# Graph attention network: one ELU attention layer, three attention and feed-forward layers

A Trainium2 kernel in raw Bass, and a series of changes to it. Each change is traced through the code, then its result is given.

The kernel handles 128 graphs in 32 groups of `T = 4`. Each group first passes four fill stages (`early`, `middle`, `late`, `end`) that compute an attention layer with ELU and residual in `elu_r`. It then runs as three units, one per layer, and a step `s` overlaps units `s - 2` to `s + 3` with whichever fill stages `stage_of` assigns to it. The sync queue moves all tiles between DRAM scratch and the chip, PE does the matrix products, ACT the exponentials and normalisations, DVE the reductions, and Pool the inverse roots, masks and final affine on `xo`. Order between engines comes from semaphores, most of which rise a fixed number of times (16 for a DMA) per unit or group and are compared with `st.nth` or `st.nth0`, inside an unrolled prologue, a two-trip loop of 24 steps and an unrolled tail.

## The inputs

The reference program's inputs, by name, type and shape:

~~~text
x: float32 [128, 128, 256]
adj: int32 [128, 128, 128]
L0_gnn_W_fc: float32 [32, 256]
L0_gnn_W_attn: float32 [1, 64]
L1_gnn_attn_w: float32 [3, 512]
L1_gnn_attn_b: float32 [3]
L1_gnn_W1: float32 [3, 256, 1024]
L1_gnn_b1: float32 [3, 1024]
L1_gnn_W2: float32 [3, 1024, 256]
L1_gnn_b2: float32 [3, 256]
L1_gnn_g1: float32 [3, 256]
L1_gnn_beta1: float32 [3, 256]
L1_gnn_g2: float32 [3, 256]
L1_gnn_beta2: float32 [3, 256]
~~~

## The kernel

This version passes the check below. Parts that the changes do not touch are left out, as marked.

~~~python
from contextlib import ExitStack
import concourse.bass as bass
from concourse import mybir
ALU = mybir.AluOpType
ACT = mybir.ActivationFunctionType
AX = mybir.AxisListType.X
F32 = mybir.dt.float32
F32R = mybir.dt.float32r
BF16 = mybir.dt.bfloat16
I32 = mybir.dt.int32
P = 128
T = 4
EPS = 1e-5
SLOPE = 0.2
BIG = 2.0 ** 100
class Step:
    def __init__(self, s, off=0, off0=0):
        self.s, self.off, self.off0 = s, off, off0
    def nth(self, unit, per=1, j=None):
        return unit * per + (per if j is None else j) + self.off * per
    def nth0(self, group, per=1, j=None):
        return group * per + (per if j is None else j) + self.off0 * per
def build(nc, x, adj, w_fc, w_attn0, attn_w, attn_b, w1, b1, w2, b2, g1, beta1, g2, beta2, out):
    B, N, D = x.shape
    L = w1.shape[0]
    F = w1.shape[2]
    O = w_fc.shape[0]
    K1 = D // P
    C = F // P
    G = B // T
    CH = 8
    PER = L * CH
    FILL = 7
    U = L * G
    assert N == P and K1 == 2 and C == 8 and L == 3 and G % CH == 0
    def layer(n):
        return n % PER // CH
    def group(n):
        return n // PER * CH + n % CH
    x_u = x.rearrange("(g t) n d -> g n t d", t=T)
    adj_u = adj.rearrange("(g t) n m -> g n t m", t=T)
    out_u = out.rearrange("(g t) n d -> g n t d", t=T)
    xs_u = nc.dram_tensor("x_scratch", (L * G, P, T, D), F32, kind="Internal").ap()
    r_u = nc.dram_tensor("r_scratch", (G, P, T, D), F32, kind="Internal").ap()
    m_u = nc.dram_tensor("m_scratch", (G, P, T, P // 2), I32, kind="Internal").ap()
    ctx = ExitStack()
    with ctx:
        def sb(name, shape, dt=F32):
            return ctx.enter_context(nc.sbuf_tensor(name, shape, dt))
        def sem(name):
            return ctx.enter_context(nc.semaphore(name))
# ... lines 52 to 123 left out
        HC = C // 2
        raw1 = [xb, [ub, vb]]
        raw2 = [hb, [xo, elu_r]]
        bank = [ctx.enter_context(nc.psum_tensor(f"bank{i}", [P, 512], F32)) for i in range(4)]
        ps_y = bank[2:4]
        turn = [0, 2, 3, 1, 2, 0, 3, 1]
        ps_s = ctx.enter_context(nc.psum_tensor("ps_s", [P, T * P], F32))
        ps_s0 = ctx.enter_context(nc.psum_tensor("ps_s0", [P, T * P], F32))
        ps_u = [ctx.enter_context(nc.psum_tensor(f"ps_u{i}", [P, 512], F32)) for i in range(2)]
# ... lines 133 to 202 left out
        elu_parts = sem("elu_parts")
        elu_sum = sem("elu_sum")
        x1_ready = sem("x1_ready")
        st3_ready = sem("st3_ready")
        mv3_ready = sem("mv3_ready")
        ve3_ready = sem("ve3_ready")
        rs3_ready = sem("rs3_ready")
        nm3_ready = sem("nm3_ready")
        x_made = sem("x_made")
        st4_ready = sem("st4_ready")
        mv4_ready = sem("mv4_ready")
        ve4_ready = sem("ve4_ready")
        rs4_ready = sem("rs4_ready")
        nm4_ready = sem("nm4_ready")
        h0_ready = sem("h0_ready")
        def live(u):
            return 0 <= u < U
        def early_step(v):
            return v - FILL if v < CH else 2 + L * (v - CH)
        stage_of = {early_step(v) + j: {} for v in range(G) for j in range(4)}
        for v in range(G):
            for j in range(4):
                stage_of[early_step(v) + j][j] = v
        def early(s):
            return stage_of.get(s, {}).get(0)
        def middle(s):
            return stage_of.get(s, {}).get(1)
        def late(s):
            return stage_of.get(s, {}).get(2)
        def end(s):
            return stage_of.get(s, {}).get(3)
        XO_IDLE = 5
        def ahead(v):
            return v > CH
        def only_middle(s):
            return middle(s) is not None and early(s) is None and late(s) is None
        def residual_x(v):
            return xin[1] if v < CH else xin[0]
        def made(v):
            return xo if v < XO_IDLE else xin[1] if v < CH else h0[v % 2]
        def low_done(eng, st, s, c):
            eng.wait_ge(g_lo_ready, st.nth(s, C, c + 1))
        def pick(units, st, u):
            if isinstance(st.off, int):
                return units[u]
            return units[bass.ds(st.off0 + u, 1)].rearrange("o n t d -> (o n) t d")
        def steps(eng, body, rest, s_rest):
            for s in range(-FILL, PER):
                if s == s_rest:
                    rest()
                body(Step(s))
            n = G // CH - 2
            with eng.Fori(0, n) as i:
                i = nc.s_assert_within(i, 0, n - 1, skip_runtime_bounds_check_because="the loop ends before n")
                for s in range(PER, 2 * PER):
                    body(Step(s, i * PER, i * CH))
            for s in range(U - PER, U + 2):
                body(Step(s))
        def by_graph(eng, dst, src, other, op):
            for t in range(T):
                ins = eng.tensor_tensor(dst[:, t, :], src[:, t, :], other(t), op)
            return ins
        def affine(eng, st, u):
            l = layer(u)
            last = l == L - 1
            eng.wait_ge(z2_ready, st.nth(u))
            by_graph(eng, xo, xo, lambda t: g2_row[:, l, :], ALU.mult).then_inc(xo_scaled, 1)
            eng.wait_ge(xo_scaled, st.nth(u))
            by_graph(eng, xo, xo, lambda t: beta2_row[:, l, :], ALU.add).then_inc(xo_shifted if last else xo_ready, 1)
        def residual(eng, st, u):
            if layer(u) == L - 1:
                eng.wait_ge(xo_shifted, st.nth0(group(u)))
                eng.wait_ge(r_in, 16 * st.nth0(group(u)))
                by_graph(eng, xo, xo, lambda t: xin[1][:, t, :], ALU.add).then_inc(xo_ready, 1)
        block = ctx.enter_context(nc.Block())
        @block.sync
        def _(sp):
            def spread(v):
                return v.partition_broadcast(P)
# ... lines 282 to 290 left out
            def raw_weights(l):
                if l >= 2:
                    sp.wait_ge(w_hi_ready, 2 * K1 * (l - 1))
                    sp.wait_ge(w_ready, 2 * K1 * (l - 1))
                    sp.wait_ge(b1_ps, l - 1)
                for k in range(K1):
                    sp.dma_start(raw1[l % 2][k].rearrange("p t d -> p (t d)"),
                                 w1[l, k * P:(k + 1) * P, :]).then_inc(w_in[l], 16)
                    sp.dma_start(raw2[l % 2][k][:, :, :], w2[l].rearrange("(c p) d -> p c d", p=P)[
                        :, k * HC:(k + 1) * HC, :]).then_inc(w_in[l], 16)
            def rest():
                raw_weights(2)
                sp.wait_ge(w_ready, 2 * K1 * 2)
                sp.wait_ge(w_hi_ready, 2 * K1 * 2)
                sp.dma_start(xo[:, 0:L, :], spread(b2)).then_inc(rows_in, 16)
                sp.dma_start(bb_row[:, :, :], spread(beta1)).then_inc(rows_in, 16)
                sp.dma_start(aw_row[:, :, :], spread(attn_w)).then_inc(rows_in, 16)
                sp.dma_start(ab_col[:, :], spread(attn_b)).then_inc(rows_in, 16)
                sp.dma_start(g1_row[:, :, :], spread(g1)).then_inc(rows_in, 16)
                sp.dma_start(g2_row[:, :, :], spread(g2)).then_inc(rows_in, 16)
                sp.dma_start(beta2_row[:, :, :], spread(beta2)).then_inc(rows_in, 16)
            raw_weights(0)
            raw_weights(1)
            def body(st):
                s = st.s
                v0, v1, v2, v3 = early(s), middle(s), late(s), end(s)
                if v3 is not None and v3 < CH:
                    sp.wait_ge(x1_ready, st.nth0(v3))
                    sp.dma_start(pick(r_u, st, v3), elu_r[:, :, :]).then_inc(r_out, 16)
                if v0 is not None and not ahead(v0):
                    if v0:
                        sp.wait_ge(h0_ready, st.nth0(v0 - 1))
                    sp.dma_start(xin[0][:, :, :], pick(x_u, st, v0)).then_inc(xin_in, 16)
                if v2 is not None and v2 <= XO_IDLE:
                    if v2:
                        sp.wait_ge(x1_ready, st.nth0(v2 - 1))
                    sp.dma_start(xin[1][:, :, :], pick(x_u, st, v2)).then_inc(xr_in, 16)
                if s == -3:
                    sp.wait_ge(w_hi_ready, 2 * K1 * L)
                    sp.wait_ge(w_ready, 2 * K1 * L)
                    sp.wait_ge(b1_ps, L)
                if live(s + 3):
                    if live(s + 2):
                        sp.wait_ge(scores_ready, st.nth(s + 2))
                    sp.dma_start(m1[(s + 3) % 2][:, :, :].bitcast(I32), pick(m_u, st, group(s + 3))).then_inc(m_in, 16)
                    if layer(s + 3) == 0 and (group(s + 3) < CH or group(s + 3) == G - 1):
                        sp.wait_ge(h_out, 16 * st.nth0(group(s + 3)))
                    if live(s + 1):
                        sp.wait_ge(u_done, st.nth(s + 1))
                    sp.dma_start(xb[(s + 3) % 2][:, :, :],
                                 pick(xs_u, st, layer(s + 3) * G + group(s + 3))).then_inc(x_in, 16)
                if live(s - 2):
                    if s >= PER and live(s + 4) and layer(s + 4) == 0 and group(s + 4) % CH == CH - 1:
                        sp.wait_ge(h_out, 16 * st.nth0(group(s + 4)))
                    sp.wait_ge(xo_ready, st.nth(s - 2))
                    l, g = layer(s - 2), group(s - 2)
                    dst = pick(out_u, st, g) if l == L - 1 else pick(xs_u, st, (l + 1) * G + g)
                    sp.dma_start(dst, xo[:, :, :]).then_inc(y_out, 16)
                if live(s - 1) and layer(s - 1) == L - 1:
                    sp.dma_start(xin[1][:, :, :], pick(r_u, st, group(s - 1))).then_inc(r_in, 16)
                if v0 is not None:
                    if v0:
                        sp.wait_ge(masks0_ready, st.nth0(v0 - 1))
                        sp.wait_ge(masks_sum, st.nth0(v0 - 1))
                    sp.dma_start(adj_i[:, :, :], pick(adj_u, st, v0)).then_inc(adj_in, 16)
                if v3 is not None:
                    sp.wait_ge(r_out, 16 * st.nth0(v3))
                    sp.wait_ge(m_out, 16 * st.nth0(v3))
                    sp.wait_ge(x_made, st.nth0(v3))
                    sp.dma_start(pick(xs_u, st, v3), made(v3)[:, :, :]).then_inc(h_out, 16)
                if v2 is not None and XO_IDLE < v2 < CH:
                    sp.wait_ge(h_out, 16 * st.nth0(v2 - 1))
                    sp.dma_start(xin[1][:, :, :], pick(x_u, st, v2)).then_inc(xr_in, 16)
                if v1 is not None:
                    sp.wait_ge(masks_ready, st.nth0(v1))
                    sp.dma_start(pick(m_u, st, v1), m_new[:, :, :].bitcast(I32)).then_inc(m_out, 16)
                if v2 is not None and v2 >= CH:
                    sp.wait_ge(x1_ready, st.nth0(v2))
                    sp.dma_start(pick(r_u, st, v2), elu_r[:, :, :]).then_inc(r_out, 16)
                v = early(s + 1)
                if v is not None and ahead(v):
                    sp.dma_start(xin[0][:, :, :], pick(x_u, st, v)).then_inc(xin_in, 16)
            steps(sp, body, rest, -FILL + 1)
            sp.wait_ge(y_out, 16 * U)
            sp.wait_ge(r_out, 16 * G)
            sp.wait_ge(h_out, 16 * G)
            sp.wait_ge(m_out, 16 * G)
        @block.tensor
        def _(pe):
# ... lines 380 to 384 left out
            def bias_shift(l):
                pe.wait_ge(w_in[l], 16 * 2 * K1)
                if l == 2:
                    pe.wait_ge(b1_ready, 1)
                for c in range(C):
                    for k in range(K1):
                        mm = pe.matmul(bank[0][:, l * C + c:l * C + c + 1],
                                       raw1[l % 2][k].rearrange("p t d -> p (t d)")[:, c * P:(c + 1) * P],
                                       beta1_col[:, l, k:k + 1], start=(k == 0), stop=(k == K1 - 1))
                mm.then_inc(b1_ps, 1)
# ... lines 395 to 397 left out
            def score_rows(scores, mask, dot, done):
                for t in range(T):
                    pe.matmul(scores[:, t * P:(t + 1) * P], dot[:, 1, t:t + 1].to_broadcast((P, P)), ident[:, :],
                              is_transpose=True, start=(t == 0), stop=True, skip_group_check=True)
                pe.matmul(scores[:, :], ident_b[:, :], mask.rearrange("p t m -> p (t m)"),
                          start=False, stop=True, skip_group_check=True).then_inc(done, 1)
            def turn_weights(dst, e, done):
                for t in range(T):
                    mm = pe.transpose(dst[:, t * P:(t + 1) * P], e[:, t, :], ident[:, :])
                mm.then_inc(done, 1)
            def aggregate(weights, rows, done):
                for t in range(T):
                    pe.matmul(ps_u[t // 2][:, t % 2 * D:(t % 2 + 1) * D], weights[:, t, :], rows[:, t, :],
                              start=True, stop=True).then_inc(done, 1)
            def body(st):
# ... lines 413 to 450 left out
                if live(s + 1):
                    pe.wait_ge(et_ready, st.nth(s + 1))
                    if late(s - 1) is not None:
                        pe.wait_ge(elu_sum, st.nth0(late(s - 1)))
                    if live(s):
                        pe.wait_ge(zt_lo_ready, st.nth(s))
# ... lines 457 to 485 left out
                if v2 is not None:
# ... lines 487 to 489 left out
                    elif late(s - 1) is not None:
                        pe.wait_ge(elu_sum, st.nth0(late(s - 1)))
                    aggregate(et0, h0[v2 % 2], agg0_done)
                second(2)
                if live(s + 2):
                    pe.wait_ge(e_ready, st.nth(s + 2))
                    turn_weights(ps_s, e1, et_ps)
                second(3)
            steps(pe, body, lambda: bias_shift(2), -FILL + 2)
        @block.scalar
        def _(act):
            def high_halves(l):
                act.wait_ge(w_in[l], 16 * 2 * K1)
                for k in range(K1):
                    act.activation(w1_hi[:, l, k, :], raw1[l % 2][k].rearrange("p t d -> p (t d)"), ACT.Copy,
                                   scale=g1_col[:, l, k:k + 1]).then_inc(w_hi_ready, 1)
                    act.activation(w2_hi[:, l, k * HC:(k + 1) * HC, :], raw2[l % 2][k][:, :, :],
                                   ACT.Copy).then_inc(w_hi_ready, 1)
# ... lines 508 to 512 left out
            def exps(e, scores, cols):
                for t in range(T):
                    src = scores[:, t * P:(t + 1) * P]
                    act.activation(e[:, t, :], src, ACT.Exp, bias=cols[:, 0, t:t + 1])
                    a = act.activation(src, src, ACT.Exp, bias=cols[:, 1, t:t + 1], scale=SLOPE)
                return a
            def normed(dst, src, rs, nm, function):
                for t in range(T):
                    a = act.activation(dst[:, t, :], src[:, t, :], function, bias=nm[:, t:t + 1], scale=rs[:, t:t + 1])
                return a
            def body(st):
                s = st.s
                v0, v1, v2, v3 = early(s), middle(s), late(s), end(s)
                def turned0():
                    if v2 is not None:
                        act.wait_ge(et0_ps, st.nth0(v2))
                        if v2:
                            act.wait_ge(agg0_done, st.nth0(v2 - 1, T))
                        act.activation(et0.rearrange("p t m -> p (t m)"), ps_s0[:, :], ACT.Copy).then_inc(et0_ready, 1)
                if live(s):
                    for c in range(C):
# ... lines 534 to 539 left out
                        if c == 1:
                            turned0()
                else:
                    turned0()
                if live(s + 1):
# ... lines 545 to 547 left out
                if live(s + 2):
                    act.wait_ge(cc_ready, st.nth(s + 2))
                    exps(e1, ps_s, cc).then_inc(e12_ready, 1)
                if v1 is not None:
                    act.wait_ge(cc0_ready, st.nth0(v1))
# ... lines 553 to 555 left out
                if v0 is not None:
                    act.wait_ge(nm4_ready, st.nth0(v0))
                    if v0 >= 2:
                        act.wait_ge(agg0_done, st.nth0(v0 - 2, T))
                    if v0 >= CH + 2:
                        act.wait_ge(h_out, 16 * st.nth0(v0 - 2))
                    normed(h0[v0 % 2], xin[0], rs4, nm4, ACT.Relu).then_inc(h0_ready, 1)
                if live(s - 1):
                    act.wait_ge(nm2_ready, st.nth(s - 1))
                    if live(s - 2):
                        act.wait_ge(y_out, 16 * st.nth(s - 2))
                    else:
                        act.wait_ge(h_out, 16 * XO_IDLE)
                    normed(xo, vb, rs2, nm2, ACT.Identity).then_inc(z2_ready, 1)
                if v3 is not None:
                    act.wait_ge(nm3_ready, st.nth0(v3))
                    normed(made(v3), elu_r, rs3, nm3, ACT.Relu).then_inc(x_made, 1)
                if v2 is not None:
                    act.wait_ge(rinv0_ready, st.nth0(v2))
                    if v2:
                        act.wait_ge(r_out, 16 * st.nth0(v2 - 1))
                        act.wait_ge(x_made, st.nth0(v2 - 1))
                    for t in range(T):
                        if t % 2 == 0:
                            act.wait_ge(agg0_done, st.nth0(v2, T, t + 2))
                        src = ps_u[t // 2][:, t % 2 * D:(t % 2 + 1) * D]
                        act.activation(elu_r[:, t, :], src, ACT.Relu, scale=rinv0[:, t:t + 1])
                        a = act.activation(src, src, ACT.Exp, scale=rinv0[:, t:t + 1])
                        if t % 2 == 1:
                            a.then_inc(elu_parts, 1)
                if live(s + 2):
                    act.wait_ge(et_ps, st.nth(s + 2))
                    if live(s + 1):
                        act.wait_ge(agg_done, st.nth(s + 1, T))
                    act.activation(et.rearrange("p t m -> p (t m)"), ps_s[:, :], ACT.Copy).then_inc(et_ready, 1)
            steps(act, body, lambda: high_halves(2), -FILL + 2)
        @block.vector
        def _(dve):
            done = [0]
            def link(ins):
                done[0] += 1
                ins.then_inc(pro, 1)
                dve.wait_ge(pro, done[0])
            link(dve.memset(neg_half[:, :], -0.5))
            dve.wait_ge(const_in, 16 * 5)
            dve.wait_ge(v_ps, 1)
            link(dve.tensor_copy(v_row.rearrange("p a d -> p (a d)"), ps_s[:, :]))
            def low_halves(l):
                dve.wait_ge(w_in[l], 16 * 2 * K1)
                for k in range(K1):
                    dve.wait_ge(w_hi_ready, 2 * (K1 * l + k) + 1)
                    dve.scalar_tensor_tensor(out=w1_lo[:, l, k, :], in0=raw1[l % 2][k].rearrange("p t d -> p (t d)"),
                                             scalar=g1_col[:, l, k:k + 1], in1=w1_hi[:, l, k, :].bitcast(F32),
                                             op0=ALU.mult, op1=ALU.subtract).then_inc(w_ready, 1)
                    dve.wait_ge(w_hi_ready, 2 * (K1 * l + k) + 2)
                    dve.tensor_tensor(w2_lo[:, l, k * HC:(k + 1) * HC, :], raw2[l % 2][k][:, :, :],
                                      w2_hi[:, l, k * HC:(k + 1) * HC, :].bitcast(F32),
                                      ALU.subtract).then_inc(w_ready, 1)
            def biases(l0, l1):
                dve.wait_ge(b1_ps, l1)
                dve.tensor_tensor(b1_eff[:, l0:l1, :].rearrange("p l c -> p (l c)"), bank[0][:, l0 * C:l1 * C],
                                  b1_col[:, l0:l1, :].rearrange("p l c -> p (l c)"), ALU.add).then_inc(b1_ready, 1)
            def rest():
                low_halves(2)
                biases(2, L)
                dve.wait_ge(rows_in, 16 * 7)
                link(dve.tensor_tensor(bb_row[:, :, :], bb_row[:, :, :], xo[:, 0:L, :], ALU.add))
            dve.wait_ge(ident_ready, 3)
            low_halves(0)
            low_halves(1)
            biases(0, 2)
            def branch_biases(nth, u, scores, sm, dot, cols, per_head, steps_sem, ready):
                dve.tensor_reduce(sm[:, 0, :], scores.rearrange("p (t m) -> p t m", t=T), AX, ALU.max)
                if per_head is None:
                    dve.tensor_copy(sm[:, 1, :], dot[:, 0, :]).then_inc(steps_sem, 1)
                else:
                    dve.tensor_scalar(sm[:, 1, :], dot[:, 0, :], per_head, None, ALU.add).then_inc(steps_sem, 1)
                dve.wait_ge(steps_sem, nth(u, 3, 1))
                dve.tensor_tensor(sm[:, 2, :], sm[:, 0, :], sm[:, 1, :], ALU.add).then_inc(steps_sem, 1)
                dve.wait_ge(steps_sem, nth(u, 3, 2))
                dve.scalar_tensor_tensor(out=sm[:, 3, :], in0=sm[:, 2, :], scalar=SLOPE, in1=sm[:, 2, :],
# ... lines 637 to 639 left out
                dve.scalar_tensor_tensor(out=cols[:, 1, :], in0=sm[:, 1, :], scalar=SLOPE, in1=sm[:, 3, :],
                                         op0=ALU.mult, op1=ALU.subtract).then_inc(ready, 1)
            def weights(nth, u, e, scores, rs, ri, e12, e_done, r_done):
                dve.wait_ge(e12, nth(u))
                for t in range(T):
                    ins = dve.scalar_tensor_tensor(out=e[:, t, :], in0=e[:, t, :], scalar=1.0,
                                                   in1=scores[:, t * P:(t + 1) * P], op0=ALU.mult, op1=ALU.max,
                                                   accum_out=rs[:, t:t + 1])
                ins.then_inc(e_done, 1)
                dve.wait_ge(e_done, nth(u))
                dve.reciprocal(ri[:, :], rs[:, :]).then_inc(r_done, 1)
            def row_dots(nth, u, dot, rows, vec, ready, graphs=range(T)):
                for t in graphs:
                    for j in range(2):
                        if t:
                            dve.wait_ge(ready, nth(u, 2 * T, 2 * t + j - 1))
                        dve.tensor_tensor_reduce(junk[:, j, :], rows[:, t, :], vec(j), 1.0, 0.0,
                                                 ALU.mult, ALU.add, dot[:, j, t:t + 1]).then_inc(ready, 1)
            def statistics(rows, st_t, ready):
                for t in range(T):
                    ins = dve.bn_stats(st_t[:, t, :], rows[:, t, :])
                ins.then_inc(ready, 1)
            def moments(st_t, mv, mv_ready):
                for t in range(T):
                    ins = dve.bn_aggr(mv[:, t, :], st_t[:, t, :])
                ins.then_inc(mv_ready, 1)
            def variance(nth, u, mv, ve, mv_ready, ve_ready):
                dve.wait_ge(mv_ready, nth(u))
                dve.tensor_scalar(ve[:, :], mv[:, :, 1], EPS, None, ALU.add).then_inc(ve_ready, 1)
            def shift(nth, u, mv, rs, nm, rs_ready, nm_ready):
                dve.wait_ge(rs_ready, nth(u))
                dve.scalar_tensor_tensor(out=nm[:, :], in0=mv[:, :, 0], scalar=-1.0, in1=rs[:, :],
                                         op0=ALU.mult, op1=ALU.mult).then_inc(nm_ready, 1)
            def body(st):
                s = st.s
                v0, v1, v2, v3 = early(s), middle(s), late(s), end(s)
                def g_low(c):
                    if live(s):
                        dve.wait_ge(gelu_done, st.nth(s, C, c + 1))
                        dve.tensor_tensor(g_lo[:, c, :], bank[turn[c]][:, :], g_hi[:, c, :].bitcast(F32),
                                          ALU.subtract).then_inc(g_lo_ready, 1)
                def first_biases():
                    if v1 is not None:
                        dve.wait_ge(scores0_ready, st.nth0(v1))
                        branch_biases(st.nth0, v1, ps_s0, small0, dots0, cc0, None, max0_steps, cc0_ready)
                def mask_sums():
                    if v1 is not None:
                        dve.wait_ge(adj_in, 16 * st.nth0(v1))
                        if v1:
                            dve.wait_ge(m_out, 16 * st.nth0(v1 - 1))
                        dve.tensor_tensor(m_new[:, :, :], adj_i[:, :, :],
                                          eye_i[:, :].unsqueeze(1).to_broadcast((P, T, P)), ALU.add).then_inc(masks_sum, 1)
                def next_dots(graphs):
                    if live(s + 3):
                        if graphs[0] == 0:
                            dve.wait_ge(x_in, 16 * st.nth(s + 3))
                            if live(s + 1):
                                dve.wait_ge(h_scaled, st.nth(s + 1))
                                dve.wait_ge(zt_ps, st.nth(s + 1))
                        l3 = layer(s + 3)
                        row_dots(st.nth, s + 3, dots[(s + 3) % 2], xb[(s + 3) % 2],
                                 lambda j: aw_row[:, l3, j * D:(j + 1) * D], dots_ready, graphs)
                def second_statistics():
                    if live(s - 1):
                        dve.wait_ge(v_done, st.nth(s - 1, 2))
                        statistics(vb, st2, st2_ready)
                        dve.wait_ge(st2_ready, st.nth(s - 1))
                def second_variance():
                    if live(s - 1):
                        moments(st2, mv2, mv2_ready)
                        variance(st.nth, s - 1, mv2, ve2, mv2_ready, ve2_ready)
                if live(s - 1):
# ... lines 712 to 714 left out
                    for r in range(2):
                        dve.wait_ge(ff2_done, st.nth(s - 1, T, 2 * r + 2))
                        dve.tensor_tensor(vb[:, 2 * r:2 * r + 2, :], ps_y[r].rearrange("p (t d) -> p t d", d=D),
                                          hb[(s - 1) % 2][:, 2 * r:2 * r + 2, :], ALU.add).then_inc(v_done, 1)
                g_low(0)
                if live(s + 1):
                    dve.wait_ge(rinv_ready, st.nth(s + 1))
                    if live(s):
                        dve.wait_ge(h_ready, st.nth(s))
# ... lines 724 to 728 left out
                    for t in range(T):
                        if t % 2 == 0:
                            dve.wait_ge(agg_done, st.nth(s + 1, T, t + 2))
                        ins = dve.scalar_tensor_tensor(
                            out=ub[:, t, :], in0=ps_u[t // 2][:, t % 2 * D:(t % 2 + 1) * D],
                            scalar=rinv[:, t:t + 1], in1=xb[(s + 1) % 2][:, t, :], op0=ALU.mult, op1=ALU.add)
                    ins.then_inc(u_done, 1)
                    dve.wait_ge(u_done, st.nth(s + 1))
# ... lines 737 to 744 left out
                if live(s + 2):
                    dve.wait_ge(scores_ready, st.nth(s + 2))
                    if live(s + 1):
                        dve.wait_ge(e12_ready, st.nth(s + 1))
                    l2 = layer(s + 2)
                    branch_biases(st.nth, s + 2, ps_s, small, dots[s % 2], cc, ab_col[:, l2:l2 + 1], max_steps, cc_ready)
                g_low(2)
                if live(s + 1):
                    dve.wait_ge(rs1_ready, st.nth(s + 1))
                    for t in range(T):
                        ins = dve.tensor_scalar(ub[:, t, :], ub[:, t, :], mv1[:, t, 0:1], rs1[:, t:t + 1],
                                                ALU.subtract, ALU.mult)
                    ins.then_inc(z_ready, 1)
                g_low(3)
                if v0 is not None:
                    dve.wait_ge(xin_in, 16 * st.nth0(v0))
                    statistics(xin[0], st4, st4_ready)
                    dve.wait_ge(st4_ready, st.nth0(v0))
                g_low(4)
                g_low(5)
                second_statistics()
                g_low(6)
                second_variance()
                g_low(7)
                if v0 is not None:
                    if not live(s):
                        dve.tensor_copy(spare[:, 2:2 + T], neg_half[:, :])
                    moments(st4, mv4, mv4_ready)
                    variance(st.nth0, v0, mv4, ve4, mv4_ready, ve4_ready)
                mask_sums()
                if live(s + 1):
                    for k in range(K1):
                        dve.wait_ge(zt_hi_ready, st.nth(s + 1, K1, k + 1))
                        ins = dve.tensor_tensor(zt_lo[:, k, :], ps_u[k][:, :], zt_hi[:, k, :].bitcast(F32),
                                                ALU.subtract)
                    ins.then_inc(zt_lo_ready, 1)
                if v0 is not None:
                    shift(st.nth0, v0, mv4, rs4, nm4, rs4_ready, nm4_ready)
                if live(s - 1):
                    shift(st.nth, s - 1, mv2, rs2, nm2, rs2_ready, nm2_ready)
                if only_middle(s):
                    first_biases()
                next_dots(range(T // 2))
                if v3 is not None:
                    dve.wait_ge(x1_ready, st.nth0(v3))
                    statistics(elu_r, st3, st3_ready)
                    dve.wait_ge(st3_ready, st.nth0(v3))
                    dve.tensor_copy(spare[:, 2:2 + T], neg_half[:, :])
                    moments(st3, mv3, mv3_ready)
                    variance(st.nth0, v3, mv3, ve3, mv3_ready, ve3_ready)
                if live(s + 2):
                    weights(st.nth, s + 2, e1, ps_s, rsum, rinv, e12_ready, e_ready, rinv_ready)
                if v3 is not None:
                    shift(st.nth0, v3, mv3, rs3, nm3, rs3_ready, nm3_ready)
                if not only_middle(s):
                    first_biases()
                next_dots(range(T // 2, T))
                if v2 is not None:
                    for r in range(2):
                        dve.wait_ge(elu_parts, st.nth0(v2, 2, r + 1))
                        rows = elu_r[:, 2 * r:2 * r + 2, :].rearrange("p t d -> p (t d)")
                        ins = dve.scalar_tensor_tensor(out=rows, in0=ps_u[r][:, :], scalar=1.0, in1=rows,
                                                       op0=ALU.min, op1=ALU.add)
                    ins.then_inc(elu_sum, 1)
                    dve.wait_ge(elu_sum, st.nth0(v2))
                    if v2 < CH:
                        dve.wait_ge(xr_in, 16 * st.nth0(v2))
                    dve.scalar_tensor_tensor(out=elu_r.rearrange("p t d -> p (t d)"),
                                             in0=elu_r.rearrange("p t d -> p (t d)"), scalar=-1.0,
                                             in1=residual_x(v2).rearrange("p t d -> p (t d)"),
                                             op0=ALU.add, op1=ALU.add).then_inc(x1_ready, 1)
                if v1 is not None:
                    weights(st.nth0, v1, e0, ps_s0, rsum0, rinv0, e12_0_ready, e0_ready, rinv0_ready)
                if v0 is not None:
                    dve.wait_ge(h0_ready, st.nth0(v0))
                    if live(s + 3):
                        dve.wait_ge(dots_ready, st.nth(s + 3, 2 * T))
                    row_dots(st.nth0, v0, dots0, h0[v0 % 2], lambda j: v_row[:, j, :], dots0_ready)
                if s - 2 == U - 1:
                    affine(dve, st, s - 2)
                    residual(dve, st, s - 2)
            steps(dve, body, rest, -FILL + 2)
        @block.gpsimd
        def _(pool):
            pool.memset(ident[:, :], 0.0).then_inc(zeroed, 1)
            pool.memset(ident_b[:, :], 0.0).then_inc(zeroed, 1)
            pool.wait_ge(zeroed, 2)
            for m in (ident, ident_b):
                pool.affine_select(out=m[:, :], in_=m[:, :], compare_op=ALU.not_equal, fill=1.0, base=0,
                                   pattern=[[-1, P]], channel_multiplier=1).then_inc(ident_ready, 1)
            pool.wait_ge(ident_ready, 2)
            pool.tensor_copy(eye_i[:, :], ident[:, :]).then_inc(ident_ready, 1)
            pool.wait_ge(ident_ready, 3)
            pool.wait_ge(pro, 1)
            def take_waits(j):
                pool.tensor_tensor(spare[:, j:j + 1], neg_half[:, 0:1], neg_half[:, 0:1], ALU.mult)
            def inverse_root(nth, u, ve, rs, ve_ready, rs_ready):
                pool.wait_ge(ve_ready, nth(u))
                pool.tensor_tensor(rs[:, :], ve[:, :], neg_half[:, :], ALU.pow).then_inc(rs_ready, 1)
            def body(st):
                s = st.s
                v0, v1, v2, v3 = early(s), middle(s), late(s), end(s)
                if live(s + 1):
                    inverse_root(st.nth, s + 1, ve1, rs1, ve1_ready, rs1_ready)
                if live(s + 1):
                    l = layer(s + 1)
                    pool.wait_ge(z_ready, st.nth(s + 1))
                    if live(s - 1):
                        pool.wait_ge(v_done, st.nth(s - 1, 2))
                    h = hb[(s + 1) % 2]
                    by_graph(pool, h, ub, lambda t: g1_row[:, l, :], ALU.mult).then_inc(h_scaled, 1)
                    pool.wait_ge(h_scaled, st.nth(s + 1))
                    by_graph(pool, h, h, lambda t: bb_row[:, l, :], ALU.add).then_inc(h_ready, 1)
                if live(s - 1):
                    inverse_root(st.nth, s - 1, ve2, rs2, ve2_ready, rs2_ready)
                if v0 is not None:
                    inverse_root(st.nth0, v0, ve4, rs4, ve4_ready, rs4_ready)
                if v3 is not None:
                    inverse_root(st.nth0, v3, ve3, rs3, ve3_ready, rs3_ready)
                if v1 is not None:
                    pool.wait_ge(masks_sum, st.nth0(v1))
                    take_waits(1)
                    pool.tensor_scalar(m_new[:, :, :], m_new[:, :, :], 0.0, -BIG,
                                       ALU.is_le, ALU.mult).then_inc(masks_ready, 1)
                if v0 is not None:
                    pool.wait_ge(adj_in, 16 * st.nth0(v0))
                    if v0:
                        pool.wait_ge(scores0_ready, st.nth0(v0 - 1))
                    take_waits(0)
                    pool.tensor_scalar(m0[:, :, :], adj_i[:, :, :], 0.0, -BIG,
                                       ALU.is_equal, ALU.mult).then_inc(masks0_ready, 1)
                if live(s - 1) and s - 1 < U - 1:
                    if live(s + 3):
                        pool.wait_ge(dots_ready, st.nth(s + 3, 2 * T))
                    if v0 is not None:
                        pool.wait_ge(dots0_ready, st.nth0(v0, 2 * T))
                    if v2 is not None:
                        pool.wait_ge(x1_ready, st.nth0(v2))
                    affine(pool, st, s - 1)
                    residual(pool, st, s - 1)
            steps(pool, body, lambda: None, -FILL + 1)
_INS = ["x", "adj", "L0_gnn_W_fc", "L0_gnn_W_attn", "L1_gnn_attn_w", "L1_gnn_attn_b", "L1_gnn_W1", "L1_gnn_b1",
        "L1_gnn_W2", "L1_gnn_b2", "L1_gnn_g1", "L1_gnn_beta1", "L1_gnn_g2", "L1_gnn_beta2"]
def kernel(**inputs):
    import numpy as np
    import concourse.bacc as bacc
    from concourse import mybir as mb
    from concourse.bass_utils import run_bass_kernel_spmd
    nc = bacc.Bacc("TRN2", target_bir_lowering=False, num_devices=1, dynamic_dma_scratch_size=1024)
    arrays, args = {}, []
    for name in _INS:
        a = np.ascontiguousarray(inputs[name])
        arrays[f"in_{name}"] = a
        args.append(nc.dram_tensor(f"in_{name}", a.shape, mb.dt.from_np(a.dtype), kind="ExternalInput").ap())
    out = nc.dram_tensor("out", inputs["x"].shape, mb.dt.float32, kind="ExternalOutput").ap()
    build(nc, *args, out)
    r = run_bass_kernel_spmd(nc, [arrays], core_ids=[0])
    return r.results[0]["out"]
~~~

## The check

Each version is built for the chip and then run in the instruction-level simulator with its race detector on. The run must end, and the outputs must be finite and agree with the reference within bounds. A version can fail by a data race (a PSUM bank conflict among them), a semaphore race, a deadlock, NaN or inf, wrong values, a read of memory that it has not written, or a refusal by the build. The simulator fills memory that was never written with NaN and refuses most reads of bytes that still belong to an earlier tile.

## Change 1, to the kernel above

~~~diff
--- before.py
+++ after.py
@@ -620,6 +620,7 @@
                 biases(2, L)
                 dve.wait_ge(rows_in, 16 * 7)
                 link(dve.tensor_tensor(bb_row[:, :, :], bb_row[:, :, :], xo[:, 0:L, :], ALU.add))
+                link(dve.tensor_scalar(beta2_row[:, L - 1, :], beta2_row[:, L - 1, :], -1.0, None, ALU.add))
             dve.wait_ge(ident_ready, 3)
             low_halves(0)
             low_halves(1)
@@ -806,13 +807,6 @@
                         ins = dve.scalar_tensor_tensor(out=rows, in0=ps_u[r][:, :], scalar=1.0, in1=rows,
                                                        op0=ALU.min, op1=ALU.add)
                     ins.then_inc(elu_sum, 1)
-                    dve.wait_ge(elu_sum, st.nth0(v2))
-                    if v2 < CH:
-                        dve.wait_ge(xr_in, 16 * st.nth0(v2))
-                    dve.scalar_tensor_tensor(out=elu_r.rearrange("p t d -> p (t d)"),
-                                             in0=elu_r.rearrange("p t d -> p (t d)"), scalar=-1.0,
-                                             in1=residual_x(v2).rearrange("p t d -> p (t d)"),
-                                             op0=ALU.add, op1=ALU.add).then_inc(x1_ready, 1)
                 if v1 is not None:
                     weights(st.nth0, v1, e0, ps_s0, rsum0, rinv0, e12_0_ready, e0_ready, rinv0_ready)
                 if v0 is not None:
@@ -873,6 +867,11 @@
                     take_waits(0)
                     pool.tensor_scalar(m0[:, :, :], adj_i[:, :, :], 0.0, -BIG,
                                        ALU.is_equal, ALU.mult).then_inc(masks0_ready, 1)
+                if v2 is not None:
+                    pool.wait_ge(elu_sum, st.nth0(v2))
+                    if v2 < CH:
+                        pool.wait_ge(xr_in, 16 * st.nth0(v2))
+                    by_graph(pool, elu_r, elu_r, lambda t: residual_x(v2)[:, t, :], ALU.add).then_inc(x1_ready, 1)
                 if live(s - 1) and s - 1 < U - 1:
                     if live(s + 3):
                         pool.wait_ge(dots_ready, st.nth(s + 3, 2 * T))
~~~

The `-1.0` term moves out of the DVE update of `elu_r` into the last layer's `beta2_row`, and Pool instead of DVE adds `residual_x(v2)` and increments `x1_ready`. Two things are to be checked: whether every reader of `elu_r` tolerates or cancels the constant left in it, and whether the new Pool wait on `elu_sum` forms no cycle with DVE's wait on `x1_ready`.

`elu_r` leaves DVE as relu + min(exp, 1), one above ELU, and Pool adds `residual_x(v2)` graph by graph. It is read by `statistics(elu_r, st3, st3_ready)`, by ACT's `normed(made(v3), elu_r, ...)` and by the store to `r_u`. The first two subtract the row mean, which carries the same constant, and the variance is unchanged. The `r_u` copy returns through `xin[1]` in `residual`, only for layer `L - 1`, where `beta2_row[:, L - 1, :]` was lowered by 1 after `rows_in` reached 16 * 7. The constants sum to zero.

DVE waits for `x1_ready` of v3 in step s; Pool raises it in step s - 1, when that group was v2. Pool's wait there is on `elu_sum`, behind ACT's `elu_parts`, which needs `x_made` of v2 - 1 and so `rs3` from Pool. `inverse_root` for v3 stands above the new add, so no circle forms. `x1_ready` still rises once per group, and the sync queue's reloads of `xin` and ACT's next write of `elu_r` remain behind it.

Verdict: it passes the check.

Result: the version passed the check.

## Change 2, to the kernel above

~~~diff
--- before.py
+++ after.py
@@ -620,6 +620,7 @@
                 biases(2, L)
                 dve.wait_ge(rows_in, 16 * 7)
                 link(dve.tensor_tensor(bb_row[:, :, :], bb_row[:, :, :], xo[:, 0:L, :], ALU.add))
+                link(dve.tensor_scalar(beta2_row[:, L - 1, :], beta2_row[:, L - 1, :], -1.0, None, ALU.add))
             dve.wait_ge(ident_ready, 3)
             low_halves(0)
             low_halves(1)
@@ -878,8 +879,6 @@
                         pool.wait_ge(dots_ready, st.nth(s + 3, 2 * T))
                     if v0 is not None:
                         pool.wait_ge(dots0_ready, st.nth0(v0, 2 * T))
-                    if v2 is not None:
-                        pool.wait_ge(x1_ready, st.nth0(v2))
                     affine(pool, st, s - 1)
                     residual(pool, st, s - 1)
             steps(pool, body, lambda: None, -FILL + 1)
~~~

The change subtracts one from the last layer's `beta2_row` during setup and drops Pool's wait on `x1_ready` before `affine`. Two things are to be checked: whether the constants carried by `elu_r`, `r_u` and `beta2_row` sum to the reference output after `residual`, and whether the remaining waits order Pool's accesses to `xo` and `xin[1]` against the other engines.

DVE's update keeps `scalar=-1.0`, so `elu_r` holds relu + min(exp, 1) - 1 plus the residual, with no surplus constant. That value is stored to `r_u` and comes back into `xin[1]` under `r_in`. For a layer-2 unit `affine` multiplies `xo` by `g2_row`, adds `beta2_row[:, 2, :]`, which setup has turned into beta2 - 1, and `residual` adds `xin[1]`. The sum is z * g2 + beta2 - 1 + r. No term supplies the missing 1, and `xo` goes straight to `out_u` with no normalisation after it. Every element of `out` is low by one, which is no rounding effect.

The order of accesses holds. `affine` waits for `z2_ready` and `xo_scaled`; `residual` waits for `xo_shifted` and for `r_in` at 16 * (group + 1). `xo_ready` guards the store and the next load into `xin[1]`, and ACT waits for `y_out` before rewriting `xo`. The dropped `x1_ready` concerns `elu_r`, which neither function touches. The kernel therefore ends, with a constant offset in its output.

Verdict: it gives wrong values.

Result: the version gave wrong values.

~~~text
output 0 (128, 128, 256): relative error 5.696e-01 (under 2e-2 is asked for); farthest at (116, 97, 95): 6.690320014953613 for 7.690336227416992
~~~

## Change 3, to the kernel above

~~~diff
--- before.py
+++ after.py
@@ -340,8 +340,6 @@
                     sp.dma_start(xb[(s + 3) % 2][:, :, :],
                                  pick(xs_u, st, layer(s + 3) * G + group(s + 3))).then_inc(x_in, 16)
                 if live(s - 2):
-                    if s >= PER and live(s + 4) and layer(s + 4) == 0 and group(s + 4) % CH == CH - 1:
-                        sp.wait_ge(h_out, 16 * st.nth0(group(s + 4)))
                     sp.wait_ge(xo_ready, st.nth(s - 2))
                     l, g = layer(s - 2), group(s - 2)
                     dst = pick(out_u, st, g) if l == L - 1 else pick(xs_u, st, (l + 1) * G + g)
~~~

The change removes the sync queue's conditional wait on `h_out` ahead of the store of `xo`. Two things are to be checked: whether the layer-0 load from `xs_u` into `xb` for groups with `group % CH == CH - 1` stays ordered after the `made(v)` store, and whether the `h_out` wait kept at the load covers every group that no other engine's wait covers.

For group 15, which is unit 31, the sync queue issues the `made(v)` store in step 26 and the load into `xb` in step 28. Between them, in step 27, it issues the load of unit 30 on `x_in`. DVE waits for that `x_in` count in `next_dots` of step 27 and increments `u_done` for unit 29 in step 28; the load of unit 31 stands behind `sp.wait_ge(u_done, st.nth(s + 1))`. The Trainium skill's page "DMA: Bandwidth & Descriptors" states that a completion increment lands only after every earlier write from that SDMA engine, and that 128 partitions use all 16. Unit 30's arrival therefore proves that the store has landed.

The kept wait names groups 0 to 7 and `G - 1`, which is 31. For group 8 + 8q + r the store is in step 24q + 5 + 3r and the load in step 24q + 21 + r. With r at most 7 they are two steps or more apart, so the same chain covers groups 8 to 30. Reuse of `h0` keeps ACT's own `h_out` wait for v0 - 2.

Verdict: it passes the check.

Result: the version passed the check.

## Change 4, on top of change 1

~~~diff
--- before.py
+++ after.py
@@ -877,8 +877,6 @@
                         pool.wait_ge(dots_ready, st.nth(s + 3, 2 * T))
                     if v0 is not None:
                         pool.wait_ge(dots0_ready, st.nth0(v0, 2 * T))
-                    if v2 is not None:
-                        pool.wait_ge(x1_ready, st.nth0(v2))
                     affine(pool, st, s - 1)
                     residual(pool, st, s - 1)
             steps(pool, body, lambda: None, -FILL + 1)
~~~

The change drops Pool's wait on `x1_ready` before `affine`, now that Pool itself performs the add that increments it. Two things are to be checked: whether `affine` and `residual` touch no bytes that need the completed `elu_r` add, and whether the waits on `z2_ready`, `xo_ready` and `r_in` order every access to `xo` and `xin[1]`.

`affine` touches `xo`, `g2_row` and `beta2_row`; `residual` touches `xo` and `xin[1]`. Neither names `elu_r`. Pool's next access to `elu_r` is the add for v2 + 1, behind `elu_sum` of that group. DVE raises it after `elu_parts`, which ACT raises after waiting for `x_made` of v2, and that lies behind `nm3_ready` and DVE's wait on `x1_ready` of v2. The earlier adds are thus complete. Their reads of `xin[1]`, for v2 < 8, end before `h_out` reaches 16 * 8, which the sync queue awaits in step 4; the first `r_in` load is issued in step 17.

ACT writes `xo` and raises `z2_ready`; `affine` waits for u + 1, multiplies, waits for `xo_scaled` and adds. In layer 2 `residual` waits for `xo_shifted` at group + 1 and `r_in` at 16 * (group + 1). `xo_ready` rises once per unit. The store waits for it, ACT waits for `y_out` before rewriting `xo`, and in step s the queue awaits `xo_ready` of unit s - 2 before loading `xin[1]` for unit s - 1. Every access is ordered.

Verdict: it passes the check.

Result: the version passed the check.

## Change 5, on top of change 4

~~~diff
--- before.py
+++ after.py
@@ -620,7 +620,6 @@
                 biases(2, L)
                 dve.wait_ge(rows_in, 16 * 7)
                 link(dve.tensor_tensor(bb_row[:, :, :], bb_row[:, :, :], xo[:, 0:L, :], ALU.add))
-                link(dve.tensor_scalar(beta2_row[:, L - 1, :], beta2_row[:, L - 1, :], -1.0, None, ALU.add))
             dve.wait_ge(ident_ready, 3)
             low_halves(0)
             low_halves(1)
~~~

The change removes the setup instruction that subtracts one from the last layer's `beta2_row`. Two things are to be checked: whether the constants left in `elu_r` and carried through `r_u` into `residual` cancel in `out`, and whether the `pro` count kept by `link` still agrees with every wait on it.

In the version it starts from, DVE leaves relu + min(exp, 1) in `elu_r` and Pool adds the residual, with no instruction subtracting 1 from `elu_r`. `elu_r` is therefore one above ELU plus residual. The layer norm behind `made(v3)` removes that constant, because mean and row shift together. The `r_u` copy does not pass through it: `r_in` brings it back into `xin[1]`, and `residual` adds it to `xo` in layer 2. There `affine` has formed z * g2 + beta2 with the plain `beta2_row`, since the instruction that lowered row `L - 1` is gone. The sum is z * g2 + beta2 + r + 1. It is stored to `out_u` as it stands, so every output element is high by one.

`link` adds one to `done[0]`, attaches one increment of `pro` and waits for that same number, so removing a call lowers count and wait together. Pool's `pool.wait_ge(pro, 1)` needs only the first call, the memset of `neg_half`. The setup runs through, and the fault is purely in the arithmetic.

Verdict: it gives wrong values.

Result: the version gave wrong values.

~~~text
output 0 (128, 128, 256): relative error 5.696e-01 (under 2e-2 is asked for); farthest at (37, 15, 131): 2.8659911155700684 for 1.8659747838974
~~~

## Change 6, on top of change 4

~~~diff
--- before.py
+++ after.py
@@ -871,6 +871,7 @@
                     pool.wait_ge(elu_sum, st.nth0(v2))
                     if v2 < CH:
                         pool.wait_ge(xr_in, 16 * st.nth0(v2))
+                    take_waits(1)
                     by_graph(pool, elu_r, elu_r, lambda t: residual_x(v2)[:, t, :], ALU.add).then_inc(x1_ready, 1)
                 if live(s - 1) and s - 1 < U - 1:
                     if live(s + 3):
~~~

The change inserts `take_waits(1)` on Pool between the waits for `elu_sum` and `xr_in` and the add into `elu_r`. Two things are to be checked: whether the write of `spare[:, 1:2]` is ordered against the mask branch's `take_waits(1)` and kept apart from DVE's columns, and whether the add into `elu_r` still follows the completion of both awaited producers.

Step -5 has v0 = 2, v1 = 1 and v2 = 0. Pool computes `rs4` for group 2, waits for `masks_sum` at 2, runs `take_waits(1)`, updates `m_new`, does the v0 masks, waits for `elu_sum` at 1 and `xr_in` at 16, and now runs `take_waits(1)` again. Both write `spare[:, 1:2]`. Completion of the first would be shown by `masks_ready` of group 1 or `masks0_ready` of group 2, and nothing that the second waits for depends on either. `xr_in` comes from a load. `elu_sum` comes from DVE, whose last Pool edge in this step is `rs4_ready`, issued before the first `take_waits(1)`. `scores0_ready` at 2 concerns `m0` of the previous step. The two writes to one column are unsynchronised: a data race on `spare`. DVE's columns 2 to 5 are apart.

The add into `elu_r` stands behind both waits in Pool's queue, so its inputs are complete.

Only the detector's rule is broken: by the Trainium skill's page "GPSIMD Engine Reference" each core serves its own 16 partitions instruction after instruction, and both writes store the same 0.25.

Verdict: it fails with a data race.

Result: the version failed with a data race.

~~~text
RaceCondition: Single-core race (core 0)
WRITE(spare) without proper synchronization with prior op WRITE(spare) which is Pool instruction #20, but this WRITE is only synchronized with Pool instructions through #19.
Prior Instruction I-31686 :  PL TensorTensor wait:S[masks_sum]>=2 out=[dt.float32@spare_set+1:[[6, 128], [1, 1]]] in=[dt.float32@neg_half_set:[[4, 128], [1, 1]], dt.float32@neg_half_set:[[4, 128], [1, 1]]] op=AluOpType.mult 
Current Instruction I-31694 :  PL TensorTensor wait:S[xr_in]>=16 out=[dt.float32@spare_set+1:[[6, 128], [1, 1]]] in=[dt.float32@neg_half_set:[[4, 128], [1, 1]], dt.float32@neg_half_set:[[4, 128], [1, 1]]] op=AluOpType.mult 
~~~

## Change 7, to the kernel above

~~~diff
--- before.py
+++ after.py
@@ -219,10 +219,12 @@
             return 0 <= u < U
         def early_step(v):
             return v - FILL if v < CH else 2 + L * (v - CH)
-        stage_of = {early_step(v) + j: {} for v in range(G) for j in range(4)}
+        def stage_step(v, j):
+            return early_step(v) + (j if v < CH or j < 3 else 4)
+        stage_of = {stage_step(v, j): {} for v in range(G) for j in range(4)}
         for v in range(G):
             for j in range(4):
-                stage_of[early_step(v) + j][j] = v
+                stage_of[stage_step(v, j)][j] = v
         def early(s):
             return stage_of.get(s, {}).get(0)
         def middle(s):
@@ -567,7 +569,7 @@
                     else:
                         act.wait_ge(h_out, 16 * XO_IDLE)
                     normed(xo, vb, rs2, nm2, ACT.Identity).then_inc(z2_ready, 1)
-                if v3 is not None:
+                if v3 is not None and v2 is not None:
                     act.wait_ge(nm3_ready, st.nth0(v3))
                     normed(made(v3), elu_r, rs3, nm3, ACT.Relu).then_inc(x_made, 1)
                 if v2 is not None:
@@ -588,6 +590,9 @@
                     if live(s + 1):
                         act.wait_ge(agg_done, st.nth(s + 1, T))
                     act.activation(et.rearrange("p t m -> p (t m)"), ps_s[:, :], ACT.Copy).then_inc(et_ready, 1)
+                if v3 is not None and v2 is None:
+                    act.wait_ge(nm3_ready, st.nth0(v3))
+                    normed(made(v3), elu_r, rs3, nm3, ACT.Relu).then_inc(x_made, 1)
             steps(act, body, lambda: high_halves(2), -FILL + 2)
         @block.vector
         def _(dve):
@@ -762,15 +767,19 @@
                     dve.wait_ge(st4_ready, st.nth0(v0))
                 g_low(4)
                 g_low(5)
-                second_statistics()
+                if v0 is None:
+                    second_statistics()
                 g_low(6)
-                second_variance()
+                if v0 is None:
+                    second_variance()
                 g_low(7)
                 if v0 is not None:
                     if not live(s):
                         dve.tensor_copy(spare[:, 2:2 + T], neg_half[:, :])
                     moments(st4, mv4, mv4_ready)
+                    second_statistics()
                     variance(st.nth0, v0, mv4, ve4, mv4_ready, ve4_ready)
+                    second_variance()
                 mask_sums()
                 if live(s + 1):
                     for k in range(K1):
@@ -778,13 +787,17 @@
                         ins = dve.tensor_tensor(zt_lo[:, k, :], ps_u[k][:, :], zt_hi[:, k, :].bitcast(F32),
                                                 ALU.subtract)
                     ins.then_inc(zt_lo_ready, 1)
+                if only_middle(s):
+                    first_biases()
+                next_dots(range(T // 2))
+                if live(s + 2):
+                    weights(st.nth, s + 2, e1, ps_s, rsum, rinv, e12_ready, e_ready, rinv_ready)
+                if not only_middle(s):
+                    first_biases()
                 if v0 is not None:
                     shift(st.nth0, v0, mv4, rs4, nm4, rs4_ready, nm4_ready)
                 if live(s - 1):
                     shift(st.nth, s - 1, mv2, rs2, nm2, rs2_ready, nm2_ready)
-                if only_middle(s):
-                    first_biases()
-                next_dots(range(T // 2))
                 if v3 is not None:
                     dve.wait_ge(x1_ready, st.nth0(v3))
                     statistics(elu_r, st3, st3_ready)
@@ -792,13 +805,9 @@
                     dve.tensor_copy(spare[:, 2:2 + T], neg_half[:, :])
                     moments(st3, mv3, mv3_ready)
                     variance(st.nth0, v3, mv3, ve3, mv3_ready, ve3_ready)
-                if live(s + 2):
-                    weights(st.nth, s + 2, e1, ps_s, rsum, rinv, e12_ready, e_ready, rinv_ready)
+                next_dots(range(T // 2, T))
                 if v3 is not None:
                     shift(st.nth0, v3, mv3, rs3, nm3, rs3_ready, nm3_ready)
-                if not only_middle(s):
-                    first_biases()
-                next_dots(range(T // 2, T))
                 if v2 is not None:
                     for r in range(2):
                         dve.wait_ge(elu_parts, st.nth0(v2, 2, r + 1))
~~~

The change moves the end stage of groups from `CH` on one step later and reorders DVE statistics, weights and shifts and ACT's `made(v3)` write. Two things are to be checked: whether each sync wait on `h_out` follows the issue of the store it counts, and whether the new DVE and ACT orders leave no cycle through `rs3_ready`, `nm3_ready` and `e12_ready`.

`stage_step(15, 3)` is 23 + 4 = 27, so the `made(v)` store of group 15 belongs to step 27. In the sync body the `v3` block with that store stands below the `live(s - 2)` block. At s = 27, unit s + 4 = 31 has layer 0 and group 15, and 15 % 8 = 7, so the condition kept in the `live(s - 2)` block holds and the queue executes `sp.wait_ge(h_out, 16 * st.nth0(group(s + 4)))`, a wait for 256. Stores of groups 0 to 14 give 240. The missing 16 come from a store behind this very wait, so the queue blocks on itself.

The `xo` store of unit 25 below the wait is never issued, and `y_out` stays at 16 * 25 = 400. ACT in step 27 needs 416 before writing `xo` for unit 26, and Pool's `affine` then waits for `z2_ready` forever.

The other orders close no circle: ACT's `exps(e1, ps_s, cc)` stands above its `nm4_ready`, `nm2_ready` and `nm3_ready` waits, and `rs3_ready` needs `ve3_ready`, which DVE raises before `shift`. The kernel deadlocks on `h_out`.

Verdict: it deadlocks.

Result: the version deadlocked.

~~~text
DeadlockException: Deadlock detected!
simulate(): machine quiescent with 17 timeline(s) still parked — deadlock:
  core 0 I-18333: parked on SemWait { wait: SyncWait { sync_type: semaphore, id: 115, ant_name: Some("y_out"), wait_mode: sem_ge_reg, wait_value: None, wait_reg: Some("Activation_tmp_18330") }, receive_overhead_ns: 8 }
  core 0 I-18334: parked on DeviceAcquire { device: Engine { engine: Activation, component: WAIT_STAGE }, role: OTHER, parts: DeviceParts { mask: 65535, mode: 0 } }
  core 0 I-18335: parked on DeviceAcquire { device: Engine { engine: Activation, component: WAIT_STAGE }, role: OTHER, parts: DeviceParts { mask: 65535, mode: 0 } }
  core 0 I-18336: parked on DeviceAcquire { device: Engine { engine: Activation, component: WAIT_STAGE }, role: OTHER, parts: DeviceParts { mask: 65535, mode: 0 } }
[cut]
~~~

## Change 8, on top of change 3

~~~diff
--- before.py
+++ after.py
@@ -219,10 +219,12 @@
             return 0 <= u < U
         def early_step(v):
             return v - FILL if v < CH else 2 + L * (v - CH)
-        stage_of = {early_step(v) + j: {} for v in range(G) for j in range(4)}
+        def stage_step(v, j):
+            return early_step(v) + (j if v < CH or j < 3 else 4)
+        stage_of = {stage_step(v, j): {} for v in range(G) for j in range(4)}
         for v in range(G):
             for j in range(4):
-                stage_of[early_step(v) + j][j] = v
+                stage_of[stage_step(v, j)][j] = v
         def early(s):
             return stage_of.get(s, {}).get(0)
         def middle(s):
@@ -333,7 +335,7 @@
                     if live(s + 2):
                         sp.wait_ge(scores_ready, st.nth(s + 2))
                     sp.dma_start(m1[(s + 3) % 2][:, :, :].bitcast(I32), pick(m_u, st, group(s + 3))).then_inc(m_in, 16)
-                    if layer(s + 3) == 0 and (group(s + 3) < CH or group(s + 3) == G - 1):
+                    if layer(s + 3) == 0 and (group(s + 3) < CH or group(s + 3) % CH == CH - 1):
                         sp.wait_ge(h_out, 16 * st.nth0(group(s + 3)))
                     if live(s + 1):
                         sp.wait_ge(u_done, st.nth(s + 1))
@@ -565,7 +567,7 @@
                     else:
                         act.wait_ge(h_out, 16 * XO_IDLE)
                     normed(xo, vb, rs2, nm2, ACT.Identity).then_inc(z2_ready, 1)
-                if v3 is not None:
+                if v3 is not None and v2 is not None:
                     act.wait_ge(nm3_ready, st.nth0(v3))
                     normed(made(v3), elu_r, rs3, nm3, ACT.Relu).then_inc(x_made, 1)
                 if v2 is not None:
@@ -586,6 +588,9 @@
                     if live(s + 1):
                         act.wait_ge(agg_done, st.nth(s + 1, T))
                     act.activation(et.rearrange("p t m -> p (t m)"), ps_s[:, :], ACT.Copy).then_inc(et_ready, 1)
+                if v3 is not None and v2 is None:
+                    act.wait_ge(nm3_ready, st.nth0(v3))
+                    normed(made(v3), elu_r, rs3, nm3, ACT.Relu).then_inc(x_made, 1)
             steps(act, body, lambda: high_halves(2), -FILL + 2)
         @block.vector
         def _(dve):
@@ -760,15 +765,19 @@
                     dve.wait_ge(st4_ready, st.nth0(v0))
                 g_low(4)
                 g_low(5)
-                second_statistics()
+                if v0 is None:
+                    second_statistics()
                 g_low(6)
-                second_variance()
+                if v0 is None:
+                    second_variance()
                 g_low(7)
                 if v0 is not None:
                     if not live(s):
                         dve.tensor_copy(spare[:, 2:2 + T], neg_half[:, :])
                     moments(st4, mv4, mv4_ready)
+                    second_statistics()
                     variance(st.nth0, v0, mv4, ve4, mv4_ready, ve4_ready)
+                    second_variance()
                 mask_sums()
                 if live(s + 1):
                     for k in range(K1):
@@ -776,13 +785,17 @@
                         ins = dve.tensor_tensor(zt_lo[:, k, :], ps_u[k][:, :], zt_hi[:, k, :].bitcast(F32),
                                                 ALU.subtract)
                     ins.then_inc(zt_lo_ready, 1)
+                if only_middle(s):
+                    first_biases()
+                next_dots(range(T // 2))
+                if live(s + 2):
+                    weights(st.nth, s + 2, e1, ps_s, rsum, rinv, e12_ready, e_ready, rinv_ready)
+                if not only_middle(s):
+                    first_biases()
                 if v0 is not None:
                     shift(st.nth0, v0, mv4, rs4, nm4, rs4_ready, nm4_ready)
                 if live(s - 1):
                     shift(st.nth, s - 1, mv2, rs2, nm2, rs2_ready, nm2_ready)
-                if only_middle(s):
-                    first_biases()
-                next_dots(range(T // 2))
                 if v3 is not None:
                     dve.wait_ge(x1_ready, st.nth0(v3))
                     statistics(elu_r, st3, st3_ready)
@@ -790,13 +803,9 @@
                     dve.tensor_copy(spare[:, 2:2 + T], neg_half[:, :])
                     moments(st3, mv3, mv3_ready)
                     variance(st.nth0, v3, mv3, ve3, mv3_ready, ve3_ready)
-                if live(s + 2):
-                    weights(st.nth, s + 2, e1, ps_s, rsum, rinv, e12_ready, e_ready, rinv_ready)
-                if v3 is not None:
+                next_dots(range(T // 2, T))
+                if v3 is not None and v2 is not None:
                     shift(st.nth0, v3, mv3, rs3, nm3, rs3_ready, nm3_ready)
-                if not only_middle(s):
-                    first_biases()
-                next_dots(range(T // 2, T))
                 if v2 is not None:
                     for r in range(2):
                         dve.wait_ge(elu_parts, st.nth0(v2, 2, r + 1))
@@ -813,6 +822,8 @@
                                              op0=ALU.add, op1=ALU.add).then_inc(x1_ready, 1)
                 if v1 is not None:
                     weights(st.nth0, v1, e0, ps_s0, rsum0, rinv0, e12_0_ready, e0_ready, rinv0_ready)
+                if v3 is not None and v2 is None:
+                    shift(st.nth0, v3, mv3, rs3, nm3, rs3_ready, nm3_ready)
                 if v0 is not None:
                     dve.wait_ge(h0_ready, st.nth0(v0))
                     if live(s + 3):
~~~

The change moves the end stage of groups from `CH` on one step later, widens the load's `h_out` condition and reorders DVE and ACT work. Two things are to be checked: whether every layer-0 load from `xs_u` comes after its `made(v)` store, and whether `shift` of `nm3` after `weights` of `e0` leaves no cycle among DVE, Pool and ACT.

For group 8 + 8q + r the `made(v)` store now falls in step 24q + 6 + 3r and the load into `xb` in step 24q + 21 + r. With r = 7 these are neighbours, 27 and 28 for group 15; the widened condition makes the load wait for `h_out` at 256, after its store was issued. With r at most 6 three steps or more separate them. The load in step s waits for `u_done` of unit s + 1, raised after DVE's wait in step s - 1 on `x_in` of unit s + 2, a load issued after the store. By the Trainium skill's page "DMA: Bandwidth & Descriptors" its 16 increments land after all earlier writes of their engines. Groups 0 to 7 wait directly.

From group 8 to group 30, the end step is the next group's middle step, and `only_middle(s)` puts `first_biases` early. ACT's v1 block, opened by `cc0_ready`, stands above `made(v3)`, so `weights` of `e0` needs no `nm3_ready`. Pool's `rs3` needs `ve3_ready`, raised before both, and precedes its mask work. `shift` then releases ACT's write at the bottom of its body. Each edge runs forward.

Verdict: it passes the check.

Result: the version passed the check.

## Change 9, to the kernel above

~~~diff
--- before.py
+++ after.py
@@ -567,7 +567,7 @@
                     else:
                         act.wait_ge(h_out, 16 * XO_IDLE)
                     normed(xo, vb, rs2, nm2, ACT.Identity).then_inc(z2_ready, 1)
-                if v3 is not None:
+                if v3 is not None and v2 is not None:
                     act.wait_ge(nm3_ready, st.nth0(v3))
                     normed(made(v3), elu_r, rs3, nm3, ACT.Relu).then_inc(x_made, 1)
                 if v2 is not None:
@@ -588,6 +588,9 @@
                     if live(s + 1):
                         act.wait_ge(agg_done, st.nth(s + 1, T))
                     act.activation(et.rearrange("p t m -> p (t m)"), ps_s[:, :], ACT.Copy).then_inc(et_ready, 1)
+                if v3 is not None and v2 is None:
+                    act.wait_ge(nm3_ready, st.nth0(v3))
+                    normed(made(v3), elu_r, rs3, nm3, ACT.Relu).then_inc(x_made, 1)
             steps(act, body, lambda: high_halves(2), -FILL + 2)
         @block.vector
         def _(dve):
@@ -762,15 +765,19 @@
                     dve.wait_ge(st4_ready, st.nth0(v0))
                 g_low(4)
                 g_low(5)
-                second_statistics()
+                if v0 is None:
+                    second_statistics()
                 g_low(6)
-                second_variance()
+                if v0 is None:
+                    second_variance()
                 g_low(7)
                 if v0 is not None:
                     if not live(s):
                         dve.tensor_copy(spare[:, 2:2 + T], neg_half[:, :])
                     moments(st4, mv4, mv4_ready)
+                    second_statistics()
                     variance(st.nth0, v0, mv4, ve4, mv4_ready, ve4_ready)
+                    second_variance()
                 mask_sums()
                 if live(s + 1):
                     for k in range(K1):
@@ -778,13 +785,17 @@
                         ins = dve.tensor_tensor(zt_lo[:, k, :], ps_u[k][:, :], zt_hi[:, k, :].bitcast(F32),
                                                 ALU.subtract)
                     ins.then_inc(zt_lo_ready, 1)
+                if only_middle(s):
+                    first_biases()
+                next_dots(range(T // 2))
+                if live(s + 2):
+                    weights(st.nth, s + 2, e1, ps_s, rsum, rinv, e12_ready, e_ready, rinv_ready)
+                if not only_middle(s):
+                    first_biases()
                 if v0 is not None:
                     shift(st.nth0, v0, mv4, rs4, nm4, rs4_ready, nm4_ready)
                 if live(s - 1):
                     shift(st.nth, s - 1, mv2, rs2, nm2, rs2_ready, nm2_ready)
-                if only_middle(s):
-                    first_biases()
-                next_dots(range(T // 2))
                 if v3 is not None:
                     dve.wait_ge(x1_ready, st.nth0(v3))
                     statistics(elu_r, st3, st3_ready)
@@ -792,13 +803,9 @@
                     dve.tensor_copy(spare[:, 2:2 + T], neg_half[:, :])
                     moments(st3, mv3, mv3_ready)
                     variance(st.nth0, v3, mv3, ve3, mv3_ready, ve3_ready)
-                if live(s + 2):
-                    weights(st.nth, s + 2, e1, ps_s, rsum, rinv, e12_ready, e_ready, rinv_ready)
+                next_dots(range(T // 2, T))
                 if v3 is not None:
                     shift(st.nth0, v3, mv3, rs3, nm3, rs3_ready, nm3_ready)
-                if not only_middle(s):
-                    first_biases()
-                next_dots(range(T // 2, T))
                 if v2 is not None:
                     for r in range(2):
                         dve.wait_ge(elu_parts, st.nth0(v2, 2, r + 1))
~~~

The change keeps the stage schedule but reorders DVE statistics, weights and shifts, and places ACT's `made(v3)` write after the `et` copy when `v2` is absent. Two things are to be checked: whether DVE's earlier `weights` and `first_biases` wait on nothing behind `nm4_ready`, and whether the sync queue's wait on `x_made` holds back nothing that the `et` copy needs.

ACT's step s runs `exps(e1, ps_s, cc)` on `cc_ready` of unit s + 2 and waits for `cc0_ready` of v1, both above its wait on `nm4_ready`. DVE's `branch_biases` publishes `cc_ready` before `g_low(2)`, so `weights` gets `e12_ready` without `nm4_ready`. `first_biases` needs scores of v1, whose `dots0` and `m0` belong to step s - 1. Behind `nm4_ready` ACT raises `h0_ready`, `z2_ready`, `x_made`, `elu_parts` and `et_ready`; PE's printed waits use `et_ready` of s + 1 and `elu_sum` of `late(s - 1)`, both products of step s - 1. `second_statistics` and `second_variance` still run once per step, in one branch or the other.

`v3` without `v2` occurs in steps 3, 5, 8 and so on. The `et` copy waits for `et_ps` of s + 2 and `agg_done` of s + 1. The sync queue issues the load of unit s + 3 and the `adj_i` load above its wait on `x_made`. Below stand the `h_out` store and, in step 3, the `m_u` store of group 8, which feed neither. ACT therefore reaches `made(v3)` and releases the queue.

Verdict: it passes the check.

Result: the version passed the check.
